# A change to a kernel

A Trainium2 kernel in raw Bass. Each change is traced through the code before it is run; then its result is given, and at the end why.

## The inputs

From the reference program:

~~~python
kernel_name = 'mk_gnn_preln_d4_gnn_r8_c9e156'
~~~

The reference program's inputs, by name, type and shape:

~~~text
x: float32 [6250, 64]
src: int32 [206250]
dst: int32 [206250]
edge_attr_8: float32 [206250, 8]
edge_type_16: int32 [206250]
edge_weight: float32 [206250]
L0_gnn_basis_msg_wt: float32 [64, 64, 16]
L0_gnn_basis_msg_bias: float32 [64, 16]
L0_gnn_basis_self_wt: float32 [64, 64, 16]
L0_gnn_basis_self_bias: float32 [64, 16]
L0_gnn_lin_comb: float32 [1, 16]
L1_gnn_weight: float32 [16, 64, 64]
L3_gnn_W_src: float32 [64, 64]
L3_gnn_b_src: float32 [64]
L3_gnn_W_tgt: float32 [64, 64]
L3_gnn_b_tgt: float32 [64]
L3_gnn_W_edge: float32 [64, 8]
L3_gnn_b_edge: float32 [64]
L3_gnn_W1: float32 [64, 192]
L3_gnn_b1: float32 [64]
L3_gnn_W2: float32 [32, 64]
L3_gnn_b2: float32 [32]
L3_gnn_W3: float32 [1, 32]
L3_gnn_b3: float32 [1]
~~~

## The kernel

This version passes the check below. Parts that the changes do not touch are left out, as marked.

~~~python
from contextlib import ExitStack
import concourse.bass as bass
from concourse import mybir
F32 = mybir.dt.float32
I32 = mybir.dt.int32
I16 = mybir.dt.int16
ALU = mybir.AluOpType
ACT = mybir.ActivationFunctionType
AX = mybir.AxisListType
P = 128
LN_EPS = 1e-5
L2_EPS = 1e-12
NEG_SLOPE = 0.01
G = 8
R = 4
def gnn_kernel(nc, x, src, dst, edge_attr, etype, eweight, msg_wt, msg_b, self_wt, self_b, lin, rel_w,
               W_src, b_src, W_tgt, b_tgt, W_edge, b_edge, W1, b1, W2, b2, W3, b3, out):
    N, D = x.shape
    E = src.shape[0]
    EA = edge_attr.shape[1]
    NREL = rel_w.shape[0]
    NBASE = msg_wt.shape[2]
    H2 = W2.shape[0]
    NODE_BLOCKS = -(-N // P)
    BG = 4
    NJ = -(-NODE_BLOCKS // BG)
    NB = NJ * BG
    NP = NB * P
    TILES = -(-E // P)
    assert NJ % 2 == 1 and NJ >= 5
    NC = -(-(TILES + NODE_BLOCKS - 1) // P)
    STEPS = NC * P
    assert STEPS % (G * R) == 0 and D == 64 and G * EA == 64 and H2 == 32
    NG = STEPS // G
    PAD_DST = NODE_BLOCKS * P - 1
    assert PAD_DST >= N
    DA = D + 1
    NH = 3
    assert NC % 2 == 1 and NC >= 5
    assert NB * P + P < 2 ** 15
    LN_SPLIT = 2 * BG
    RW = (4 + EA) * P + 1
    NT = G
    ACC_ROWS = NP + P
    EDGE = 2
    with ExitStack() as ctx:
        def sb(name, shape, dt=F32):
            return ctx.enter_context(nc.sbuf_tensor(name, shape, dt))
        def sem(name):
            return ctx.enter_context(nc.semaphore(name))
        def dram(name, shape, dt=F32):
            return nc.dram_tensor(name, shape, dt).ap()
        rec_d = dram("rec_d", (STEPS, RW), I32)
        start_d = dram("start_d", (STEPS,))
        blk_d = dram("blk_d", (STEPS,), I32)
        rel_d = dram("rel_d", (STEPS, P), I16)
        attr_s = dram("attr_s", (NG, P, G * EA))
        tab0 = dram("tab0", (NP, D))
        tab1 = dram("tab1", (NP, NREL * D))
        acc_d = [[dram(f"acc_d{m}_{t}", (ACC_ROWS, D)) for t in range(NT)] for m in range(NH)]
        src_d = dram("src_d", (STEPS, P), I16)
        tab3 = dram("tab3", (NP, 2 * D))
        X = sb("X", [P, NB * D])
        H = sb("H", [P, NB * DA])
        TMP = sb("TMP", [P, NB * D])
        AG = sb("AG", [P, NB * D])
        Xv = X[:].rearrange("p (b f) -> p b f", f=D)
        Hv = H[:].rearrange("p (b f) -> p b f", f=DA)[:, :, 0:D]
        Hone = H[:].rearrange("p (b f) -> p b f", f=DA)[:, :, D:DA]
        TMPv = TMP[:].rearrange("p (b f) -> p b f", f=D)
        AGv = AG[:].rearrange("p (b f) -> p b f", f=D)
        s1 = sb("s1", [P, NB])
        s2 = sb("s2", [P, NB])
        s3 = sb("s3", [P, NB])
        srcT = sb("srcT", [P, STEPS], I32)
        rowT = sb("rowT", [P, STEPS], I32)
        relT = sb("relT", [P, STEPS])
        wT = sb("wT", [P, STEPS])
        blkR = sb("blkR", [1, STEPS], I32)
        idx = sb("idx", [P, R, G], I32)
        gat = sb("gat", [P, R, G * 2 * D])
        S = sb("S", [P, 2, G, P])
        ST = sb("ST", [P, 2, G, P])
        attrG = sb("attrG", [P, R, G * EA])
# ... lines 85 to 94 left out
        TO = sb("TO", [P, BG * NREL * D])
        HS = sb("HS", [P, 2, BG * DA])
        HT = sb("HT", [DA, 2, BG * P])
# ... lines 98 to 107 left out
        WR = sb("WR", [D, NREL * D])
# ... lines 109 to 111 left out
        be = sb("be", [D, 1])
# ... lines 113 to 140 left out
        blkf = sb("blkf", [P, 1])
        blki = sb("blki", [P, 1], I32)
        fld = gat[:, 2, 0:4 * P]
        fld16 = gat[:, 2, 4 * P:5 * P].bitcast(I16).rearrange("p (t e) -> p t e", t=2)
        eo = gat[:, 3, :]
        ps = [ctx.enter_context(nc.psum_tensor(f"ps{i}", [P, 512], F32)) for i in range(8)]
        SEMS = """src_rows gathers_begun turns_begun zero_ok pool_const const_ok edges_in lin_in w_in w0_ok rel_in mlp_in mlp_const mlp_T mlp_Tc
            mlp_mm mlp_c web_in rec_out attr_out start_out start_in base_mm tcol_ok stair_f
            stair_T stair_e stair_out tiles_ok blk_in stair_done dve stair_d x_in ln_var ln_std ln_ok hs_ok
            hT_ps ht_ok proj_ps proj_mv nrm_in nrm_out tabs_zero hop_go hop_ST hop_M msg_ps msg_ok sum_ps rows_ok dup_ok sum_mv idx_ok mm_ok S_ok acc_ok
            esc_ok ST_ok aT_ps aT_ok pre_ps pre_ok h1_ps h1_sb h1_ok h2_ps h2_sb h2_ok e_ps ge_ok pass_ok out_in
            """.split()
        sems = {n: sem(n) for n in SEMS}
        gather_ok = [sem(f"gather_ok{r}") for r in range(R)]
        scat_ok = [sem(f"scat_ok{h}") for h in range(2)]
        rows_in = [sem(f"rows_in{r}") for r in range(R)]
        attr_in = [sem(f"attr_in{r}") for r in range(R)]
        tab_out = [sem(f"tab_out{h}") for h in range(2)]
        stair_g = [sem(f"stair_g{h}") for h in range(2)]
        sum_in = [sem(f"sum_in{h}") for h in range(2)]
        block = ctx.enter_context(nc.Block())
        s_ = sems
        FULL = E // STEPS
        REST = E - FULL * STEPS
        NFULL = N // P
        PZ = next(u for u in range(1, 64) if ACC_ROWS % (P * u) == 0 and ACC_ROWS // (P * u) <= G)
        NREST = N - NFULL * P
        TF = E // P
        EREST = (E - TF * P) * EA
        assert 0 < EREST and STEPS - TF - 1 <= P and P * EA <= 2 * G * D
        def wait(eng, semaphore, value):
            if not isinstance(value, int) or value > 0:
                eng.wait_ge(semaphore, value)
        def turns(eng, n, body):
            body(0)
            with eng.Fori(1, n - 1) as i:
                body(i)
            body(n - 1)
        def column_turns(eng, body):
            body(0, 0)
            with eng.Fori(0, (NC - 3) // 2) as i:
                for h in range(2):
                    body(i * 2 + (h + 1), 1 - h)
            body(NC - 2, 1)
            body(NC - 1, 0)
        @block.sync
        def _(sp):
# ... lines 188 to 197 left out
            sp.dma_start(linB[:], lin.to_broadcast([DA, NBASE])).then_inc(s_["w_in"], 16)
            sp.dma_start(WR[:].rearrange("i (r o) -> i r o", r=NREL), rel_w.rearrange("r i o -> i r o")).then_inc(s_["rel_in"], 16)
            col = lambda a: a.rearrange("(p u) -> p u", u=1)
            sp.wait_ge(s_["zero_ok"], 2)
# ... lines 202 to 221 left out
            sp.dma_start(rec_d.rearrange("(p c) j -> p c j", c=NC)[:, :, RW - 1:RW], q[:].bitcast(I32).rearrange("p (c u) -> p c u", u=1),
                         allow_slow_non_contiguous=True).then_inc(s_["rec_out"], 16)
            sp.wait_ge(s_["start_out"], 16)
            sp.dma_start(startB, start_d.rearrange("(u s) -> u s", u=1).to_broadcast([P, STEPS])).then_inc(s_["start_in"], 16)
            def tables(n, tab, width):
                hb = BG // 2
                def group(j):
                    for h in range(2):
                        sp.wait_ge(s_["proj_mv"], (n * NJ + j) * BG + (h + 1) * hb)
                        if not isinstance(j, int):
                            sp.sem_inc(s_["turns_begun"], 1)
                        sp.dma_start(tab.rearrange("(p b) f -> p b f", p=P)[:, bass.ds(j * BG + h * hb, hb), :],
                                     TO[:, h * hb * width:(h + 1) * hb * width].rearrange("p (b f) -> p b f", f=width)).then_inc(tab_out[h], 16)
                turns(sp, NJ, group)
            tables(0, tab0, D)
            with sp.Fori(0, NC) as c:
                sp.wait_ge(s_["stair_f"], c + 1)
                sp.dma_start(rel_d[bass.ds(c * P, P), :], fld16[:, 1, :]).then_inc(s_["stair_out"], 16)
                sp.dma_start(src_d[bass.ds(c * P, P), :], fld16[:, 0, :]).then_inc(s_["stair_out"], 16)
                sp.dma_start(blk_d[bass.ds(c * P, P)].rearrange("(p u) -> p u", u=1), blki[:]).then_inc(s_["stair_out"], 16)
                sp.wait_ge(s_["stair_e"], c + 1)
                sp.dma_start(attr_s[bass.ds(c * (P // G), P // G), :, :].rearrange("g p m -> p g m"),
# ... lines 244 to 252 left out
            for m in range(NH):
                for t in range(NT):
                    sp.wait_ge(s_["mm_ok"], R + 1 + (m * NT + t) * ((NG - 2 * R) // (NH * NT)))
                    sp.dma_start(acc_d[m][t].rearrange("(p u b) f -> p u (b f)", p=P, u=PZ),
                                 pre[:, 0, 0:ACC_ROWS * D // (P * PZ)].rearrange("p (v w) -> p v w", v=1).to_broadcast([P, PZ, ACC_ROWS * D // (P * PZ)])).then_inc(s_["tabs_zero"], 16)
            tables(1, tab1, NREL * D)
            for m in range(NH):
                sp.wait_ge(s_["hop_go"], 2 * m + 1)
                def rows(i):
                    for r in range(R):
                        g = i * R + r
                        wait(sp, s_["hop_M"], m * NG + g - R + 1)
                        for t, tab in enumerate((rel_d, src_d)):
                            sp.dma_start(raw[:, r, t, :], tab[bass.ds(g * G, G), :].rearrange("(u k) e -> u (k e)", u=1)
                                         .to_broadcast([P, G * P])).then_inc(rows_in[r], 16)
                turns(sp, NG // R, rows)
                for h in range(2):
                    sp.wait_ge(scat_ok[h], (m + 1) * NG * 16 * (G // 2))
                sp.wait_ge(s_["hop_go"], 2 * m + 2)
                for t in range(NT):
                    if t >= 2:
                        sp.wait_ge(s_["sum_mv"], m * NT + t - 1)
                    sp.dma_start((TMPv, TO[:, 0:NB * D].rearrange("p (b f) -> p b f", f=D))[t % 2],
                                 acc_d[m][t][0:NP, :].rearrange("(p b) f -> p b f", p=P)).then_inc(sum_in[t % 2], 16)
            tables(2, tab3, 2 * D)
            sp.wait_ge(s_["proj_mv"], 3 * NJ * BG)
            def edge_rows(i):
                for r in range(R):
                    g = i * R + r
                    wait(sp, s_["ST_ok"], g - R + 1)
                    sp.dma_start(raw[:, r, 0, :], rel_d[bass.ds(g * G, G), :].rearrange("(u k) e -> u (k e)", u=1)
                                 .to_broadcast([P, G * P])).then_inc(rows_in[r], 16)
                    wait(sp, s_["aT_ps"], g - R + 1)
                    sp.dma_start(attrG[:, r, :], attr_s[bass.ds(g, 1), :, :].rearrange("g p m -> (g p) m")).then_inc(attr_in[r], 16)
            for h in range(2):
                sp.wait_ge(tab_out[h], 48 * NJ)
            turns(sp, NG // R, edge_rows)
            sp.wait_ge(s_["pass_ok"], 1)
            sp.dma_start(out[0:NFULL * P, :].rearrange("(b p) f -> p b f", p=P), Xv[:, 0:NFULL, :]).then_inc(s_["out_in"], 16)
            sp.dma_start(out[NFULL * P:N, :], Xv[0:NREST, NFULL, :]).then_inc(s_["out_in"], 16)
            sp.wait_ge(s_["out_in"], 32)
        @block.gpsimd
        def _(pool):
# ... lines 296 to 306 left out
            def records(c, h):
                pool.wait_ge(s_["tcol_ok"], c + 1)
                if not isinstance(c, int):
                    pool.sem_inc(s_["gathers_begun"], 1)
                pool.indirect_dma_start(rec_buf[h][:, 0:RW].bitcast(I32), None, rec_d,
                                        bass.IndirectOffsetOnAxis(ap=tcol[:, h:h + 1], axis=0)).then_inc(stair_g[h], 16)
            column_turns(pool, records)
            def gathers(n, table, width):
                with pool.Fori(0, NG // R) as i:
                    for r in range(R):
                        pool.wait_ge(s_["idx_ok"], i * R + n * NG + r + 1)
                        pool.sem_inc(s_["gathers_begun"], 1)
                        for k in range(G):
                            pool.indirect_dma_start(gat[:, r, k * width:(k + 1) * width], None, table,
                                                    bass.IndirectOffsetOnAxis(ap=idx[:, r, k:k + 1], axis=0)).then_inc(gather_ok[r], 16)
            for h in range(2):
                pool.wait_ge(tab_out[h], 16 * NJ)
            pool.wait_ge(s_["attr_out"], 16 * NC)
            gathers(0, tab0, D)
            for h in range(2):
                pool.wait_ge(tab_out[h], 32 * NJ)
            gathers(1, tab1.rearrange("n (r f) -> (n r) f", f=D), D)
            pool.wait_ge(s_["tabs_zero"], 16 * NH * NT)
            for m in range(NH):
                def scatters(i):
                    for r in range(R):
# ... lines 333 to 336 left out
                        for k in range(G):
                            if k % (G // 2) == 0:
                                h = k // (G // 2)
                                wait(pool, scat_ok[h], (m * NG + g) * 16 * (G // 2))
                                if not isinstance(g, int):
                                    pool.sem_inc(s_["gathers_begun"], 1)
                            pool.indirect_dma_start(acc_d[m][k], bass.IndirectOffsetOnAxis(ap=idx[:, r, k:k + 1], axis=0),
                                                    gat[:, r, k * D:(k + 1) * D], None, compute_op=ALU.add).then_inc(scat_ok[k // (G // 2)], 16)
                turns(pool, NG // R, scatters)
            for h in range(2):
                pool.wait_ge(tab_out[h], 48 * NJ)
            gathers(EDGE, tab3, 2 * D)
        @block.scalar
        def _(act):
            parts = [0]
            def std(b0, b1):
                parts[0] += 1
                act.wait_ge(s_["ln_var"], parts[0])
                act.activation(s3[:, b0:b1], s2[:, b0:b1], ACT.Sqrt).then_inc(s_["ln_std"], 1)
            std(0, LN_SPLIT)
            std(LN_SPLIT, NB)
            act.wait_ge(s_["mlp_T"], 1)
            act.copy(W1t[:], ps[0][0:D, 0:4 * D]).then_inc(s_["mlp_Tc"], 1)
            act.copy(W2t[:], ps[1][:, 0:2 * H2])
            act.copy(W3t[:], ps[1][0:2 * H2, P:P + 2]).then_inc(s_["mlp_Tc"], 2)
            act.wait_ge(s_["mlp_mm"], 1)
            act.wait_ge(s_["zero_ok"], 2)
            act.copy(W4[:], ps[2][0:DA, 0:4 * D]).then_inc(s_["mlp_c"], 1)
            act.activation(b1c[:], ps[3][:, 0:1], ACT.Identity, bias=b1s[:, 0:1]).then_inc(s_["mlp_c"], 1)
            act.copy(We[:], ps[3][0:EA, D:2 * D]).then_inc(s_["mlp_c"], 1)
            def turn(n, ln_parts):
                def stage(j, q):
                    wait(act, s_["hT_ps"], n * NJ + j - 1)
                    act.copy(HS[:, q, :], H[:, bass.ds(j * (BG * DA), BG * DA)]).then_inc(s_["hs_ok"], 1)
                    act.wait_ge(s_["hT_ps"], n * NJ + j + 1)
                    wait(act, s_["proj_ps"], (n * NJ + j - 1) * BG)
                    act.copy(HT[:, q, :], ps[q][0:DA, :]).then_inc(s_["ht_ok"], 1)
                def move(j):
                    for b in range(BG):
                        if b % 2 == 0:
                            wait(act, tab_out[b // 2], (n * NJ + j) * 16)
                        act.wait_ge(s_["proj_ps"], (n * NJ + j) * BG + b + 1)
                        bank = 2 + 2 * (b % 2)
                        block_cols = bass.ds(j * (BG * D) + b * D, D)
                        if n == 0:
                            act.copy(TO[:, b * D:(b + 1) * D], ps[bank][:, 0:D])
                            ins = act.copy(AG[:, block_cols], ps[bank][:, D:2 * D])
                        elif n == 1:
                            act.copy(TO[:, b * NREL * D:b * NREL * D + 512], ps[bank][:])
                            ins = act.copy(TO[:, b * NREL * D + 512:(b + 1) * NREL * D], ps[bank + 1][:])
                        else:
                            act.copy(TO[:, b * 2 * D:(b + 1) * 2 * D], ps[bank][:, 0:2 * D])
                            act.copy(TMP[:, block_cols], ps[bank][:, 2 * D:3 * D])
                            ins = act.copy(AG[:, block_cols], ps[bank][:, 3 * D:4 * D])
                        ins.then_inc(s_["proj_mv"], 1)
                act.wait_ge(s_["ln_ok"], ln_parts - 1)
                stage(0, 0)
                stage(1, 1)
                move(0)
                if n > 0:
                    std(LN_SPLIT, NB)
                act.wait_ge(s_["ln_ok"], ln_parts)
                stage(2, 0)
                move(1)
                with act.Fori(1, (NJ - 1) // 2) as i:
                    for h in range(2):
                        stage(i * 2 + (h + 1), 1 - h)
                        move(i * 2 + h)
                move(NJ - 1)
            turn(0, 2)
            def attributes(c):
                act.wait_ge(s_["stair_T"], c + 1)
                wait(act, s_["attr_out"], c * 16)
                for hb in range(2):
                    o = eo.rearrange("p (s a) -> p a s", a=EA)[:, 4 * hb:4 * hb + 4, :]
                    ins = act.copy(o, ps[5 + hb][:].rearrange("p (a s) -> p a s", a=4))
                ins.then_inc(s_["stair_e"], 1)
            turns(act, NC, attributes)
            def indices(n, table):
                with act.Fori(0, NG // R) as i:
                    for r in range(R):
                        act.wait_ge(s_["mm_ok"], i * R + n * NG + r + 1)
                        act.copy(idx[:, r, :], table[:, bass.ds(i * (R * G) + r * G, G)]).then_inc(s_["idx_ok"], 1)
            act.wait_ge(s_["stair_done"], 1)
            indices(0, srcT)
            act.wait_ge(s_["nrm_in"], 1)
            act.activation(s3[:], s2[:], ACT.Sqrt).then_inc(s_["nrm_out"], 1)
            std(0, LN_SPLIT)
            turn(1, 4)
            indices(1, rowT)
            std(0, NB)
            for m in range(NH):
                def out_rows(i):
                    for r in range(R):
                        g = i * R + r
                        act.wait_ge(s_["sum_ps"], m * NG + g + 1)
                        for h in range(2):
                            wait(act, scat_ok[h], (m * NG + g - R + 1) * 16 * (G // 2))
                        act.copy(idx[:, r, :], rowT[:, bass.ds(g * G, G)])
                        act.copy(gat[:, r, 0:G * D], ps[2 + r % 2][:]).then_inc(s_["rows_ok"], 1)
                turns(act, NG // R, out_rows)
            std(0, LN_SPLIT)
            turn(2, 7)
            for r in range(R):
                act.wait_ge(s_["mm_ok"], EDGE * NG + r + 1)
                act.copy(idx[:, r, :], srcT[:, r * G:(r + 1) * G]).then_inc(s_["idx_ok"], 1)
            def attr_turn(g, h):
                act.wait_ge(s_["aT_ps"], g + 1)
                act.copy(attrT[:, h, :], ps[5 * h][0:G * EA, 0:P]).then_inc(s_["aT_ok"], 1)
            def edges(i):
                for r in range(R):
# ... lines 448 to 457 left out
                    act.wait_ge(s_["mm_ok"], g + (EDGE * NG + R))
                    act.copy(idx[:, q, :], srcT[:, bass.ds((g + (R - 1)) * G, G)]).then_inc(s_["idx_ok"], 1)
            attr_turn(0, 0)
            attr_turn(1, 1)
            turns(act, NG // R, edges)
        @block.tensor
        def _(pe):
# ... lines 465 to 472 left out
            pe.transpose(ps[2][0:DA, 2 * D:3 * D], At[:], ident[0:D, 0:D]).then_inc(s_["mlp_T"], 1)
            pe.wait_ge(s_["mlp_Tc"], 3)
            pe.matmul(ps[2][0:DA, D:2 * D], As[:], W1t[:, 0:D], start=True, stop=True)
            pe.matmul(ps[2][0:DA, 3 * D:4 * D], At[:], W1t[:, D:2 * D], start=True, stop=True)
            pe.matmul(ps[3][:, 0:1], W1t[:, 2 * D:4 * D], be[:], start=True, stop=True)
            pe.matmul(ps[3][0:EA, D:2 * D], Ae[:], W1t[:, 2 * D:3 * D], start=True, stop=True).then_inc(s_["mlp_mm"], 1)
            pe.wait_ge(s_["base_mm"], 1)
            pe.matmul(ps[7][:, 0:1], lower[:], tot[:], start=True, stop=True).then_inc(s_["base_mm"], 1)
            def project(n, w, width, k):
                def turn(j, q):
                    pe.wait_ge(s_["hs_ok"], n * NJ + j + 1)
                    wait(pe, s_["ht_ok"], n * NJ + j - 1)
                    for b in range(BG):
                        ins = pe.transpose(ps[q][0:DA, b * P:(b + 1) * P], HS[:, q, b * DA:(b + 1) * DA], ident[:])
                    ins.then_inc(s_["hT_ps"], 1)
                def products(j, q):
                    pe.wait_ge(s_["ht_ok"], n * NJ + j + 1)
                    for b in range(BG):
                        bank = 2 + 2 * (b % 2)
                        wait(pe, s_["proj_mv"], (n * NJ + j) * BG + b - 1)
                        for w0 in range(0, width, 512):
                            c = min(512, width - w0)
                            ins = pe.matmul(ps[bank + w0 // 512][:, 0:c], HT[0:k, q, b * P:(b + 1) * P], w[0:k, w0:w0 + c],
                                            start=True, stop=True)
                        ins.then_inc(s_["proj_ps"], 1)
                turn(0, 0)
                for j in (0, 1):
                    turn(j + 1, 1 - j)
                    products(j, j)
                with pe.Fori(1, (NJ - 1) // 2) as i:
                    for h in range(2):
                        turn(i * 2 + (h + 1), 1 - h)
                        products(i * 2 + h, h)
                products(NJ - 1, 0)
            def segment(n):
                def groups(i):
                    for r in range(R):
                        pe.wait_ge(gather_ok[r], i * (16 * G) + (n * (NG // R) + 1) * 16 * G)
                        pe.wait_ge(s_["S_ok"], i * R + n * NG + r + 1)
                        wait(pe, s_["acc_ok"], (i * R + n * NG + r - 1) * G)
                        for k in range(G):
                            ins = pe.matmul(ps[6 + r % 2][:, k * D:(k + 1) * D], S[:, r % 2, k, :], gat[:, r, k * D:(k + 1) * D],
                                            start=True, stop=True)
                        ins.then_inc(s_["mm_ok"], 1)
                turns(pe, NG // R, groups)
            pe.wait_ge(s_["mlp_c"], 3)
            pe.wait_ge(s_["w0_ok"], 1)
            project(0, W0, 2 * D, DA)
            pe.wait_ge(s_["proj_mv"], NJ * BG)
            def columns(c, h):
                pe.wait_ge(s_["stair_f"], c + 1)
                for f in range(4):
                    src_ap = fld[:, f * P:(f + 1) * P] if f != 2 else rec_buf[h][:, 2 * P:3 * P]
                    pe.transpose(ps[4][:, f * P:(f + 1) * P], src_ap, ident[:])
                wait(pe, s_["stair_e"], c)
                for a in range(EA):
                    ins = pe.transpose(ps[5 + a // 4][:, (a % 4) * P:(a % 4 + 1) * P],
                                       rec_buf[h][:, 4 * P:(4 + EA) * P].rearrange("p (e a) -> p a e", a=EA)[:, a, :], ident[:])
                ins.then_inc(s_["stair_T"], 1)
            column_turns(pe, columns)
            pe.wait_ge(s_["stair_e"], NC)
# ... lines 534 to 538 left out
            regs = [pe.alloc_register(f"pe_blk{k}") for k in range(G)]
            def spread(bank, g, h, attributes):
                pe.reg_load(regs, blkR[0:1, bass.ds(g * G, G)])
                cols = [pe.snap(x_, min_val=0, max_val=(NODE_BLOCKS - 1) * D) for x_ in regs]
                if attributes:
                    pe.matmul(ps[bank][:], attrT[:, h, :], Web[:].rearrange("p k f -> p (k f)"), start=True, stop=True)
                for k in range(G):
                    ins = pe.matmul(ps[bank][:, k * D:(k + 1) * D], ST[:, h, k, :], AG[:, bass.ds(cols[k], D)],
                                    start=not attributes, stop=True, skip_group_check=attributes)
                return ins
            for m in range(NH):
                def spread_next(g, h):
                    pe.wait_ge(s_["hop_ST"], m * NG + g + 1)
                    spread(h, g, h, False).then_inc(s_["msg_ps"], 1)
                def hops(i):
                    for r in range(R):
                        g, h = i * R + r, r % 2
                        if not (isinstance(g, int) and g == NG - 1):
                            spread_next(g + 1, 1 - h)
                        pe.wait_ge(s_["msg_ok"], m * NG + g + 1)
                        wait(pe, s_["rows_ok"], m * NG + g - 1)
                        for k in range(G):
                            ins = pe.matmul(ps[2 + h][:, k * D:(k + 1) * D], S[:, h, k, :], pre[:, h, k * D:(k + 1) * D],
                                            start=True, stop=True)
                        ins.then_inc(s_["sum_ps"], 1)
                spread_next(0, 0)
                turns(pe, NG // R, hops)
            project(2, W4, 4 * D, DA)
            pe.wait_ge(s_["web_in"], 16 * G)
            def attr_turn(g, i, r):
                pe.wait_ge(attr_in[r], (i + 1) * 16)
                if not isinstance(g, int):
                    pe.sem_inc(s_["turns_begun"], 1)
                pe.transpose(ps[5 * (r % 2)][0:G * EA, 0:P], attrG[:, r, :], ident[:]).then_inc(s_["aT_ps"], 1)
            def first_layer(g, h):
                pe.wait_ge(s_["ST_ok"], g + 1)
                pe.wait_ge(s_["aT_ok"], g + 1)
                spread(1, g, h, True).then_inc(s_["pre_ps"], 1)
            def third_layer(g):
                pe.wait_ge(s_["h2_ok"], g + 1)
                for k in range(G // 2):
                    ins = pe.matmul(ps[4][:, 2 * k:2 * k + 2], h2r[:, k * P:(k + 1) * P], W3t[:], start=True, stop=True)
                ins.then_inc(s_["e_ps"], 1)
            def segment_edges(g, r):
                h = r % 2
                pe.wait_ge(s_["ge_ok"], g + 1)
                pe.wait_ge(s_["acc_ok"], (EDGE * NG + g - 1) * G)
                for k in range(G):
                    ins = pe.matmul(ps[6 + h][:, k * D:(k + 1) * D], S[:, h, k, :], gat[:, r, k * 2 * D:k * 2 * D + D],
                                    start=True, stop=True)
                ins.then_inc(s_["mm_ok"], 1)
            def edges(i):
                for r in range(R):
# ... lines 592 to 596 left out
                    for k in range(G // 2):
                        ins = pe.transpose(ps[2][:, k * P:(k + 1) * P], pre[:, 0, k * P:(k + 1) * P], ident[:])
                    ins.then_inc(s_["h1_ps"], 1)
                    if not (isinstance(g, int) and g == 0):
                        third_layer(g - 1)
                    if not last:
                        first_layer(g + 1, (r + 1) % 2)
                    pe.wait_ge(s_["h1_ok"], g + 1)
                    pe.matmul(ps[3][0:2 * H2, :], W2t[:], h1r[:], start=True, stop=True).then_inc(s_["h2_ps"], 1)
                    if not (isinstance(g, int) and g == 0):
                        segment_edges(g - 1, (r - 1) % R)
# ... lines 608 to 614 left out
        def _(dve):
            steps = [0]
            def chain(ins):
                steps[0] += 1
                ins.then_inc(s_["dve"], 1)
                dve.wait_ge(s_["dve"], steps[0])
            def wide(a):
                return a[:].rearrange("p (b u) -> p b u", u=1).to_broadcast([P, NB, D])
# ... lines 623 to 641 left out
            def layernorm(*bounds):
                for b0, b1 in zip(bounds, bounds[1:]):
                    parts[0] += 1
                    xb, hb, tb = Xv[:, b0:b1], Hv[:, b0:b1], TMPv[:, b0:b1]
                    t1, t2, t3 = s1[:, b0:b1], s2[:, b0:b1], s3[:, b0:b1]
                    per_row = t1.rearrange("p (b u) -> p b u", u=1).to_broadcast([P, b1 - b0, D])
                    chain(dve.tensor_reduce(t1, xb, AX.X, ALU.add))
                    chain(dve.tensor_scalar(t1, t1, 1.0 / D, None, ALU.mult))
                    chain(dve.tensor_tensor(hb, xb, per_row, ALU.subtract))
                    chain(dve.tensor_tensor(tb, hb, hb, ALU.mult))
                    chain(dve.tensor_reduce(t2, tb, AX.X, ALU.add))
                    chain(dve.tensor_scalar(t2, t2, 1.0 / D, LN_EPS, ALU.mult, ALU.add))
                    dve.sem_inc(s_["ln_var"], 1)
                    dve.wait_ge(s_["ln_std"], parts[0])
                    chain(dve.reciprocal(t1, t3))
                    chain(dve.scalar_tensor_tensor(hb, hb, 0.0, per_row, ALU.max, ALU.mult))
                    dve.sem_inc(s_["ln_ok"], 1)
# ... lines 659 to 700 left out
            def tiles_of(c, h):
                dve.tensor_copy(tcol[:, h:h + 1], tile_i[:, bass.ds(c, 1)]).then_inc(s_["tcol_ok"], 1)
            def columns(c, h):
                if not (isinstance(c, int) and c == NC - 1):
                    tiles_of(c + 1, 1 - h)
                rec = rec_buf[h][:].bitcast(I32)
                dve.wait_ge(stair_g[h], (c + 2 - h) * 8)
                wait(dve, s_["stair_out"], c * 48)
                dve.tensor_tensor(blkf[:], rec_buf[h][:, RW - 1:RW], stepN[:, bass.ds(c, 1)], ALU.add)
                dve.tensor_copy(fld[:, 0:P], rec[:, 0:P])
# ... lines 711 to 716 left out
                dve.scalar_tensor_tensor(fld[:, 3 * P:4 * P], fld[:, 0:P], float(NREL), fld[:, 3 * P:4 * P],
                                         ALU.mult, ALU.add).then_inc(s_["stair_d"], 1)
                dve.wait_ge(s_["stair_d"], c * 3 + 2)
                dve.tensor_scalar(fld16[:, 1, :], fld[:, P:2 * P], nblk[:, 0:1], None, ALU.add)
                dve.tensor_scalar(fld[:, P:2 * P], fld[:, P:2 * P], nblk[:, 0:1], None, ALU.add).then_inc(s_["stair_f"], 1)
                dve.wait_ge(s_["stair_T"], c + 1)
                dve.tensor_copy(srcT[:, bass.ds(c * P, P)], ps[4][:, 0:P])
                dve.tensor_copy(relT[:, bass.ds(c * P, P)], ps[4][:, P:2 * P])
                dve.tensor_copy(wT[:, bass.ds(c * P, P)], ps[4][:, 2 * P:3 * P])
                dve.tensor_copy(rowT[:, bass.ds(c * P, P)], ps[4][:, 3 * P:4 * P]).then_inc(s_["stair_d"], 1)
                dve.wait_ge(s_["stair_d"], c * 3 + 3)
            tiles_of(0, 0)
            column_turns(dve, columns)
            dve.sem_inc(s_["stair_done"], 1)
            def steps_of(t, g, width=P):
                return t[:, bass.ds(g * G, G)].rearrange("p (k u) -> p k u", u=1).to_broadcast([P, G, width])
            def steps_of1(t):
                return t[:].rearrange("p (k u) -> p k u", u=1).to_broadcast([P, G, D])
            nview = iotaN[:].rearrange("p (u n) -> p u n", u=1).to_broadcast([P, G, P])
            def one_hot(n, g, h):
                wait(dve, s_["mm_ok"], n * NG + g + (R - 1))
                dve.tensor_tensor(S[:, h, :, :], steps_of(relT, g), nview, ALU.is_equal).then_inc(s_["S_ok"], 1)
            regs = [dve.alloc_register(f"dve_blk{k}") for k in range(G)]
            def accumulate(n, i, r, acc):
                dve.reg_load(regs, blkR[0:1, bass.ds(i * (R * G) + r * G, G)])
                cols = [dve.snap(x_, min_val=0, max_val=(NODE_BLOCKS - 1) * D) for x_ in regs]
                dve.wait_ge(s_["mm_ok"], i * R + (n * NG + r + R + 1))
                for k in range(G):
                    if isinstance(i, int) and n == 0 and (i * R + r) * G + k < 2:
                        pass
                    else:
                        dve.wait_ge(s_["acc_ok"], i * (R * G) + ((n * NG + r) * G + k - 1))
                    a = (acc, TMP)[k % 2][:, bass.ds(cols[k], D)]
                    dve.tensor_tensor(a, a, ps[6 + r % 2][:, k * D:(k + 1) * D], ALU.add).then_inc(s_["acc_ok"], 1)
            def finish(n, acc):
                dve.wait_ge(s_["acc_ok"], (n + 1) * NG * G)
                chain(dve.tensor_tensor(acc[:], acc[:], TMP[:], ALU.add))
            def message_pass(n, acc):
                chain(dve.memset(TMP[:], 0.0))
                one_hot(n, 0, 0)
                def groups(i):
                    for r in range(R):
                        g = i * R + r
                        if not (isinstance(g, int) and g == NG - 1):
                            one_hot(n, g + 1, (r + 1) % 2)
                        accumulate(n, i, r, acc)
                turns(dve, NG // R, groups)
                finish(n, acc)
# ... lines 765 to 776 left out
            layernorm(0, NB)
            dve.wait_ge(s_["tabs_zero"], 16 * NH * NT)
            chain(dve.tensor_copy(AGv, Hv))
            mask = lower[:].rearrange("p (u n) -> p u n", u=1).to_broadcast([P, G, P])
            for m in range(NH):
                dve.sem_inc(s_["hop_go"], 1)
                def spreader(g, i, r):
                    dve.wait_ge(rows_in[r], (m * (NG // R) + i + 1) * 32)
                    dve.tensor_scalar(ST[:, r % 2, :, :].rearrange("p k e -> p (k e)"), raw[:, r, 0, :], iotaP[:, 0:1], None,
                                      ALU.is_equal).then_inc(s_["hop_ST"], 1)
                def same_src(g, r):
                    wait(dve, s_["sum_ps"], m * NG + g - 1)
                    dve.tensor_tensor(S[:, r % 2, :, :], raw[:, r, 1, :].rearrange("p (k e) -> p k e", k=G), steps_of(srcT, g),
                                      ALU.is_equal).then_inc(s_["hop_M"], 1)
                def targets(g, h):
                    dve.wait_ge(s_["hop_M"], g + 1)
                    wait(dve, s_["dup_ok"], g * 4)
                    later = TMP[:, 0:G * P].rearrange("p (k e) -> p k e", k=G)
                    dve.tensor_tensor(later, S[:, h, :, :], mask, ALU.mult).then_inc(s_["dup_ok"], 1)
                    dve.tensor_scalar(away[:], srcT[:, bass.ds(g * G, G)], -1.0, junkP[:, 0:1], ALU.mult, ALU.add)
                    dve.wait_ge(s_["dup_ok"], g * 4 + 1)
                    dve.tensor_reduce(dups[:], later, AX.X, ALU.add).then_inc(s_["dup_ok"], 1)
                    dve.wait_ge(s_["dup_ok"], g * 4 + 2)
                    dve.scalar_tensor_tensor(away[:], dups[:], 0.5, away[:], ALU.is_gt, ALU.mult).then_inc(s_["dup_ok"], 1)
                    dve.wait_ge(s_["dup_ok"], g * 4 + 3)
                    dve.tensor_tensor(rowT[:, bass.ds(g * G, G)], away[:], srcT[:, bass.ds(g * G, G)], ALU.add).then_inc(s_["dup_ok"], 1)
                def weighted(g, r):
                    dve.wait_ge(s_["msg_ps"], m * NG + g + 1)
                    dve.tensor_tensor(pre[:, r % 2, :].rearrange("p (k f) -> p k f", f=D),
                                      ps[r % 2][:].rearrange("p (k f) -> p k f", f=D),
                                      steps_of(wT, g, D), ALU.mult).then_inc(s_["msg_ok"], 1)
                def ahead(g, r):
                    same_src(g, r)
                    if m == 0:
                        targets(g, r % 2)
                    weighted(g, r)
                def groups(i):
                    for r in range(R):
                        g = i * R + r
                        if not (isinstance(g, int) and g == NG - 1):
                            ahead(g + 1, (r + 1) % R)
                        if not (isinstance(g, int) and g >= NG - 2):
                            spreader(g + 2, i if r < R - 2 else i + 1, (r + 2) % R)
                spreader(0, 0, 0)
                ahead(0, 0)
                spreader(1, 0, 1)
                turns(dve, NG // R, groups)
                dve.wait_ge(s_["sum_ps"], (m + 1) * NG)
                dve.sem_inc(s_["hop_go"], 1)
                for t in range(NT):
                    dve.wait_ge(sum_in[t % 2], (m * (NT // 2) + t // 2 + 1) * 16)
                    part = (TMP[:], TO[:, 0:NB * D])[t % 2]
                    if t == 0:
                        chain(dve.tensor_copy(AG[:], part))
                    else:
                        chain(dve.tensor_tensor(AG[:], AG[:], part, ALU.add))
                    dve.sem_inc(s_["sum_mv"], 1)
                chain(dve.tensor_tensor(Hv, Hv, AGv, ALU.add))
            chain(dve.scalar_tensor_tensor(Xv, Hv, 0.25, Xv, ALU.mult, ALU.add))
            layernorm(0, LN_SPLIT, NB)
            def spreader(g, i, r):
                dve.wait_ge(rows_in[r], NH * (NG // R) * 32 + (i + 1) * 16)
                dve.tensor_scalar(ST[:, r % 2, :, :].rearrange("p k e -> p (k e)"), raw[:, r, 0, :], iotaP[:, 0:1], None,
                                  ALU.is_equal).then_inc(s_["ST_ok"], 1)
            def rows_of(r, part):
                return gat[:, r, :].rearrange("p (k f) -> p k f", f=2 * D)[:, :, part * D:(part + 1) * D]
            def first_layer(g, i, r):
                dve.wait_ge(s_["pre_ps"], g + 1)
                dve.wait_ge(gather_ok[r], i * (16 * G) + (EDGE * (NG // R) + 1) * 16 * G)
                dve.tensor_tensor(pre[:, 0, :].rearrange("p (k f) -> p k f", f=D), ps[1][:].rearrange("p (k f) -> p k f", f=D),
                                  rows_of(r, 1), ALU.add).then_inc(s_["pre_ok"], 1)
            def scale(g, r):
                dve.wait_ge(s_["e_ps"], g + 1)
                dve.tensor_scalar(esc[:], ps[4][:, 0:G], b3c[:, 0:1], 0.0, ALU.add, ALU.max).then_inc(s_["esc_ok"], 1)
                dve.wait_ge(s_["esc_ok"], g + 1)
                dve.tensor_tensor(rows_of(r, 0), rows_of(r, 0), steps_of1(esc), ALU.mult).then_inc(s_["ge_ok"], 1)
# ... lines 853 to 877 left out
_INS = ['x', 'src', 'dst', 'edge_attr_8', 'edge_type_16', 'edge_weight', 'L0_gnn_basis_msg_wt', 'L0_gnn_basis_msg_bias',
# ... lines 879 to 881 left out
def kernel(**inputs):
# ... lines 883 to 888 left out
    for name in _INS:
        a = _np.ascontiguousarray(inputs[name])
        arrays[f"in_{name}_dram"] = a
        args.append(nc.dram_tensor(f"in_{name}_dram", a.shape, _mybir.dt.from_np(a.dtype), kind="ExternalInput").ap())
    o = nc.dram_tensor("out_0_dram", inputs['x'].shape, _mybir.dt.float32, kind="ExternalOutput").ap()
# ... lines 894 to 897 left out
~~~

## The check

Each version is built for the chip and then run in the instruction-level simulator with its race detector on. The run must end, and the outputs must be finite and agree with the reference within bounds. A version can fail by a data race, a semaphore race, a deadlock, NaN or inf, wrong values, a read of memory that it has not written, or a refusal by the build. The simulator fills memory that was never written with NaN and refuses most reads of bytes that still belong to an earlier tile. The race detector takes semaphore waits and drains, with what follows from them, as order. Queue order serves between TensorE's matmuls and transposes, except in the row-tile case below; on another engine it does not order a compute instruction's write after an earlier compute instruction's read, whatever the distance. It also counts as data races, when nothing orders them, two engines on one PSUM bank and 32-partition quadrant, reads included; two matmuls from different row tiles of one tiling mode into one bank and quadrant; and two Pool instructions in which different Q7 cores both read or both write the same 16 partitions, the cores being counted from each operand's start partition. A wait on an engine's compute instruction covers its earlier compute instructions. Most reads of SBUF or PSUM bytes last written under another tensor's name are refused, padding included.

## Change 1, to the kernel above

~~~diff
--- before.py
+++ after.py
@@ -38,7 +38,7 @@
     NH = 3
     assert NC % 2 == 1 and NC >= 5
     assert NB * P + P < 2 ** 15
-    LN_SPLIT = 2 * BG
+    LN_SPLIT = 3 * BG
     RW = (4 + EA) * P + 1
     NT = G
     ACC_ROWS = NP + P
@@ -62,8 +62,9 @@
         tab3 = dram("tab3", (NP, 2 * D))
         X = sb("X", [P, NB * D])
         H = sb("H", [P, NB * DA])
-        TMP = sb("TMP", [P, NB * D])
-        AG = sb("AG", [P, NB * D])
+        pair = sb("pair", [P, 2, NB * D])
+        TMP = pair[:, 0, :]
+        AG = pair[:, 1, :]
         Xv = X[:].rearrange("p (b f) -> p b f", f=D)
         Hv = H[:].rearrange("p (b f) -> p b f", f=DA)[:, :, 0:D]
         Hone = H[:].rearrange("p (b f) -> p b f", f=DA)[:, :, D:DA]
@@ -156,8 +157,10 @@
         rows_in = [sem(f"rows_in{r}") for r in range(R)]
         attr_in = [sem(f"attr_in{r}") for r in range(R)]
         tab_out = [sem(f"tab_out{h}") for h in range(2)]
+        def sum_buf(t):
+            return AG if t == 0 else (TMP, gat[:].rearrange("p r f -> p (r f)")[:, 0:NB * D])[t % 2]
         stair_g = [sem(f"stair_g{h}") for h in range(2)]
-        sum_in = [sem(f"sum_in{h}") for h in range(2)]
+        sum_in = [sem(f"sum_in{h}") for h in range(3)]
         block = ctx.enter_context(nc.Block())
         s_ = sems
         FULL = E // STEPS
@@ -270,10 +273,10 @@
                     sp.wait_ge(scat_ok[h], (m + 1) * NG * 16 * (G // 2))
                 sp.wait_ge(s_["hop_go"], 2 * m + 2)
                 for t in range(NT):
-                    if t >= 2:
-                        sp.wait_ge(s_["sum_mv"], m * NT + t - 1)
-                    sp.dma_start((TMPv, TO[:, 0:NB * D].rearrange("p (b f) -> p b f", f=D))[t % 2],
-                                 acc_d[m][t][0:NP, :].rearrange("(p b) f -> p b f", p=P)).then_inc(sum_in[t % 2], 16)
+                    if t >= 3:
+                        sp.wait_ge(s_["sum_mv"], m * (NT - 1) + t - 2)
+                    sp.dma_start(sum_buf(t).rearrange("p (b f) -> p b f", f=D),
+                                 acc_d[m][t][0:NP, :].rearrange("(p b) f -> p b f", p=P)).then_inc(sum_in[min(t, 1 + t % 2)], 16)
             tables(2, tab3, 2 * D)
             sp.wait_ge(s_["proj_mv"], 3 * NJ * BG)
             def edge_rows(i):
@@ -368,40 +371,61 @@
                 def stage(j, q):
                     wait(act, s_["hT_ps"], n * NJ + j - 1)
                     act.copy(HS[:, q, :], H[:, bass.ds(j * (BG * DA), BG * DA)]).then_inc(s_["hs_ok"], 1)
+                def stationary(j, q):
                     act.wait_ge(s_["hT_ps"], n * NJ + j + 1)
                     wait(act, s_["proj_ps"], (n * NJ + j - 1) * BG)
                     act.copy(HT[:, q, :], ps[q][0:DA, :]).then_inc(s_["ht_ok"], 1)
+                def move_pair(j, u):
+                    wait(act, tab_out[u], (n * NJ + j) * 16)
+                    if n == 1:
+                        for b in (2 * u, 2 * u + 1):
+                            act.wait_ge(s_["proj_ps"], (n * NJ + j) * BG + b + 1)
+                            if isinstance(j, int) and j * BG + b >= NODE_BLOCKS:
+                                act.sem_inc(s_["proj_mv"], 1)
+                                continue
+                            for w in range(2):
+                                ins = act.copy(TO[:, b * NREL * D + w * 512:b * NREL * D + (w + 1) * 512], ps[2 + 2 * (b % 2) + w][:])
+                            ins.then_inc(s_["proj_mv"], 1)
+                        return
+                    act.wait_ge(s_["proj_ps"], (n * NJ + j) * BG + 2 * u + 2)
+                    two = ps[2 + u][:, 0:2 * width].rearrange("p (b f) -> p b f", b=2)
+                    cols = bass.ds(j * (BG * D) + 2 * u * D, 2 * D)
+                    tw = width // 2
+                    act.copy(TO[:, 2 * u * tw:2 * (u + 1) * tw].rearrange("p (b f) -> p b f", b=2), two[:, :, 0:tw])
+                    if n == 0:
+                        ins = act.copy(AG[:, cols].rearrange("p (b f) -> p b f", b=2), two[:, :, tw:2 * tw])
+                    else:
+                        for t in range(2):
+                            ins = act.copy(pair[:, t, cols].rearrange("p (b f) -> p b f", b=2), two[:, :, tw + t * D:tw + (t + 1) * D])
+                    ins.then_inc(s_["proj_mv"], 2)
                 def move(j):
-                    for b in range(BG):
-                        if b % 2 == 0:
-                            wait(act, tab_out[b // 2], (n * NJ + j) * 16)
-                        act.wait_ge(s_["proj_ps"], (n * NJ + j) * BG + b + 1)
-                        bank = 2 + 2 * (b % 2)
-                        block_cols = bass.ds(j * (BG * D) + b * D, D)
-                        if n == 0:
-                            act.copy(TO[:, b * D:(b + 1) * D], ps[bank][:, 0:D])
-                            ins = act.copy(AG[:, block_cols], ps[bank][:, D:2 * D])
-                        elif n == 1:
-                            act.copy(TO[:, b * NREL * D:b * NREL * D + 512], ps[bank][:])
-                            ins = act.copy(TO[:, b * NREL * D + 512:(b + 1) * NREL * D], ps[bank + 1][:])
-                        else:
-                            act.copy(TO[:, b * 2 * D:(b + 1) * 2 * D], ps[bank][:, 0:2 * D])
-                            act.copy(TMP[:, block_cols], ps[bank][:, 2 * D:3 * D])
-                            ins = act.copy(AG[:, block_cols], ps[bank][:, 3 * D:4 * D])
-                        ins.then_inc(s_["proj_mv"], 1)
+                    move_pair(j, 0)
+                    move_pair(j, 1)
+                width = (2 * D, NREL * D, 4 * D)[n]
                 act.wait_ge(s_["ln_ok"], ln_parts - 1)
                 stage(0, 0)
                 stage(1, 1)
-                move(0)
+                stationary(0, 0)
+                stationary(1, 1)
+                stage(2, 0)
+                move_pair(0, 0)
                 if n > 0:
                     std(LN_SPLIT, NB)
+                move_pair(0, 1)
+                stationary(2, 0)
                 act.wait_ge(s_["ln_ok"], ln_parts)
-                stage(2, 0)
+                stage(3, 1)
                 move(1)
-                with act.Fori(1, (NJ - 1) // 2) as i:
+                stationary(3, 1)
+                stage(4, 0)
+                move(2)
+                with act.Fori(1, (NJ - 3) // 2) as i:
                     for h in range(2):
-                        stage(i * 2 + (h + 1), 1 - h)
-                        move(i * 2 + h)
+                        stationary(i * 2 + (h + 2), h)
+                        stage(i * 2 + (h + 3), 1 - h)
+                        move(i * 2 + (h + 1))
+                stationary(NJ - 1, 0)
+                move(NJ - 2)
                 move(NJ - 1)
             turn(0, 2)
             def attributes(c):
@@ -488,12 +512,19 @@
                 def products(j, q):
                     pe.wait_ge(s_["ht_ok"], n * NJ + j + 1)
                     for b in range(BG):
-                        bank = 2 + 2 * (b % 2)
-                        wait(pe, s_["proj_mv"], (n * NJ + j) * BG + b - 1)
-                        for w0 in range(0, width, 512):
-                            c = min(512, width - w0)
-                            ins = pe.matmul(ps[bank + w0 // 512][:, 0:c], HT[0:k, q, b * P:(b + 1) * P], w[0:k, w0:w0 + c],
-                                            start=True, stop=True)
+                        if width <= 256:
+                            bank, c0 = 2 + b // 2, (b % 2) * width
+                            if b % 2 == 0:
+                                wait(pe, s_["proj_mv"], (n * NJ + j) * BG + b - 2)
+                            ins = pe.matmul(ps[bank][:, c0:c0 + width], HT[0:k, q, b * P:(b + 1) * P], w[0:k, :], start=True, stop=True)
+                        elif isinstance(j, int) and j * BG + b >= NODE_BLOCKS:
+                            pe.sem_inc(s_["proj_ps"], 1)
+                            continue
+                        else:
+                            wait(pe, s_["proj_mv"], (n * NJ + j) * BG + b - 1)
+                            for w0 in range(0, width, 512):
+                                ins = pe.matmul(ps[2 + 2 * (b % 2) + w0 // 512][:], HT[0:k, q, b * P:(b + 1) * P], w[0:k, w0:w0 + 512],
+                                                start=True, stop=True)
                         ins.then_inc(s_["proj_ps"], 1)
                 turn(0, 0)
                 for j in (0, 1):
@@ -823,13 +854,12 @@
                 turns(dve, NG // R, groups)
                 dve.wait_ge(s_["sum_ps"], (m + 1) * NG)
                 dve.sem_inc(s_["hop_go"], 1)
-                for t in range(NT):
-                    dve.wait_ge(sum_in[t % 2], (m * (NT // 2) + t // 2 + 1) * 16)
-                    part = (TMP[:], TO[:, 0:NB * D])[t % 2]
-                    if t == 0:
-                        chain(dve.tensor_copy(AG[:], part))
-                    else:
-                        chain(dve.tensor_tensor(AG[:], AG[:], part, ALU.add))
+                dve.wait_ge(sum_in[0], (m + 1) * 16)
+                for t in range(1, NT):
+                    buf = 1 + t % 2
+                    loads = (NT - 1, NT // 2 - 1, NT // 2)[buf]
+                    dve.wait_ge(sum_in[buf], (m * loads + (t + 1) // 2 if buf == 2 else m * loads + t // 2) * 16)
+                    chain(dve.tensor_tensor(AG[:], AG[:], sum_buf(t), ALU.add))
                     dve.sem_inc(s_["sum_mv"], 1)
                 chain(dve.tensor_tensor(Hv, Hv, AGv, ALU.add))
             chain(dve.scalar_tensor_tensor(Xv, Hv, 0.25, Xv, ALU.mult, ALU.add))
~~~

### Trace

1. Hunks in order.
 - `LN_SPLIT` goes from 8 to 12 blocks.
 - `TMP` and `AG` become the halves of one tensor `pair`.
 - `sum_buf(t)` is new: AG for t = 0, otherwise TMP (even t) or the first NB*D columns of `gat` (odd t). `sum_in` grows to three semaphores.
 - Sync's sum loop: the `sum_mv` threshold, destination and semaphore index `min(t, 1 + t % 2)` change.
 - ScalarE's `turn`: `stage` is split into `stage` and `stationary`, `move` into two `move_pair`, the order is skewed, and pad blocks are skipped for n = 1.
 - TensorE's `products`: narrow widths pack two blocks per bank (banks 2, 3); pad blocks for n = 1 only do `pe.sem_inc`.
 - VectorE's sum loop: waits on `sum_in[0]`, then for t = 1..7 on `sum_in[buf]`.

2. `pair`: is the geometry unchanged? `TMP = pair[:, 0, :]` and `AG = pair[:, 1, :]` are [P, NB*D], unit step inside a partition, the same bytes in total. Partition comes from dim 0 and offsets such as `bass.ds(cols[k], D)` stay on the free axis. Legal.

3. `LN_SPLIT = 12`: `stage(2, 0)` reads blocks 8..11 of H and now sits before the wait for `ln_parts`. The first layernorm part covers blocks 0..11, and `ln_ok >= ln_parts - 1` precedes it. For n = 2, `move_pair(0, u)` writes TMP blocks 0..3 while the second part uses TMP from block 12. The ranges are disjoint.

4. ScalarE's skewed order against TensorE's, first trips (n = 0). `stage(0,0)`, `stage(1,1)` give `hs_ok` 2; TensorE runs `turn(0)`, `turn(1)`, so `hT_ps` is 2. `stationary(0)` and `stationary(1)` give `ht_ok` 2, `stage(2)` needs `hT_ps >= 1`. `products(0)` fills `proj_ps` to 4, `move(0)` drains, and `stationary(2)` needs `hT_ps >= 3` (`turn(2)` follows `products(0)`) and `proj_ps >= 4`. `stage(3)` precedes `move(1)`, so `turn(3)` is not starved after `products(1)`.
 Loop: i = 1..(NJ-5)/2 runs stationary 4..NJ-2, stage 5..NJ-1, move 3..NJ-3; the tail does stationary NJ-1 and moves NJ-2, NJ-1. Every index occurs once. No cycle here.

5. Packed banks. For j = 1, b = 0 waits `proj_mv >= 2`, so the first pair of j = 0 has left bank 2; b = 2 waits `proj_mv >= 4`, so bank 3 is empty. ScalarE reads only after `proj_ps` reaches 4j + 2u + 2, both blocks of the bank. Each matmul is a group of its own, so the second one's `start=True` clears only status bits; the Trainium skill's PSUM page says data is kept. Bank 3 after the hops: ScalarE's last `out_rows` reads precede its `stage(0,0)`, whose `hs_ok` TensorE awaits. That ordering closes it.

6. Pad blocks for n = 1: `pe.sem_inc(s_["proj_ps"], 1)` directly follows a matmul that is still in flight when block b-1 is real. The PSUM page says an increment on a sequencer instruction is not a completion signal. So for NODE_BLOCKS not a multiple of 4, ScalarE's `proj_ps` wait for the last real block could be met by that increment. Whether this arises depends on N and on how `sem_inc` is carried out. It stays a possible semaphore race, in the n = 1 turn.

7. Sum loop, sync side, m = 0, evaluating `sum_in[min(t, 1 + t % 2)]`:
 - t = 0: min(0, 1) = 0, AG.
 - t = 1: min(1, 2) = 1, gat.
 - t = 2: min(2, 1) = 1, TMP.
 - t = 3: min(3, 2) = 2, gat.
 - t = 4, 5, 6, 7: 1, 2, 1, 2.
 So `sum_in[1]` gets t = 1, 2, 4, 6 (four loads) and `sum_in[2]` gets t = 3, 5, 7 (three).

8. Sum loop, VectorE side, m = 0: `dve.wait_ge(sum_in[0], 16)` is met by t = 0. At t = 1, `buf = 1 + t % 2` = 2, and the wait is `sum_in[2] >= (0 * 4 + 1) * 16 = 16`. Its `loads` tuple (7, 3, 4) likewise expects three loads on index 1 and four on index 2, the opposite of step 7.

9. Can anything else raise `sum_in[2]` to 16 before that wait? Only t = 3's DMA. Sync must first pass `sp.wait_ge(s_["sum_mv"], m * (NT - 1) + t - 2)`, which for m = 0, t = 3 is `sum_mv >= 1`. The sole increment, `dve.sem_inc(s_["sum_mv"], 1)`, follows the add for t = 1, behind VectorE's wait. VectorE waits for sync's t = 3 load and sync waits for VectorE's t = 1 add: a cycle on every schedule, independent of N and E.

10. Remaining places, briefly. Direct load into AG: VectorE waits `sum_ps >= (m + 1) * NG` before `hop_go`, and TensorE's later sum matmuls cover the earlier `spread` reads, so no reader of AG is left. Loads into `gat`: sync has waited for both `scat_ok` counts, so the scatters have read it. `gat` holds R*G*2*D = 4096 columns, and TO's NB*D slice was limited by BG*NREL*D. The left-out lines of `scatters`, `columns`, `edges` and `kernel` do not bear on step 9.

11. Weighing: the cycle of steps 7 to 9 is certain at the first hop's sums. The pad-block increment of step 6 comes earlier in time, yet it needs an N with padding and a sequencer increment that overtakes the matmul, so it is only possible. The forecast is a deadlock: VectorE on `sum_in[2]`, sync on `sum_mv`.

Verdict before the run: it deadlocks (chance of passing: 2 in 100).

### Result

The version failed with a semaphore race.

~~~text
SemaphoreRace: Activation (I-2666) waits for semaphore $140 proj_ps >= 100, which can be met by PE (I-3935) (incremented it to 100) and also by PE (I-3942) (incremented it to 102): on hardware the wait may pass after either.
~~~

## Trying a fix

Step 6: I-3942 to 102 is likely the pad `pe.sem_inc`, unordered after I-3935's 100. It must wait for earlier `proj_ps` increments. `act.sem_inc` has the same slip on `proj_mv`. Steps 7 to 9's hidden cycle needs odd loads on `sum_in[2]`.

~~~diff
--- before.py
+++ after.py
@@ -277,5 +277,5 @@
                         sp.wait_ge(s_["sum_mv"], m * (NT - 1) + t - 2)
                     sp.dma_start(sum_buf(t).rearrange("p (b f) -> p b f", f=D),
-                                 acc_d[m][t][0:NP, :].rearrange("(p b) f -> p b f", p=P)).then_inc(sum_in[min(t, 1 + t % 2)], 16)
+                                 acc_d[m][t][0:NP, :].rearrange("(p b) f -> p b f", p=P)).then_inc(sum_in[min(2 * t, 1 + t % 2)], 16)
             tables(2, tab3, 2 * D)
             sp.wait_ge(s_["proj_mv"], 3 * NJ * BG)
@@ -382,4 +382,5 @@
                             act.wait_ge(s_["proj_ps"], (n * NJ + j) * BG + b + 1)
                             if isinstance(j, int) and j * BG + b >= NODE_BLOCKS:
+                                act.wait_ge(s_["proj_mv"], (n * NJ + j) * BG + b)
                                 act.sem_inc(s_["proj_mv"], 1)
                                 continue
@@ -519,4 +520,5 @@
                             ins = pe.matmul(ps[bank][:, c0:c0 + width], HT[0:k, q, b * P:(b + 1) * P], w[0:k, :], start=True, stop=True)
                         elif isinstance(j, int) and j * BG + b >= NODE_BLOCKS:
+                            pe.wait_ge(s_["proj_ps"], (n * NJ + j) * BG + b)
                             pe.sem_inc(s_["proj_ps"], 1)
                             continue
~~~

Each pad increment now follows completion of every earlier increment of its semaphore, so it cannot stand in for an unfinished matmul or copy. The awaited counts come from the same engine's earlier instructions, so no cycle arises. The new index gives loads 0, 2, 1, 2, 1, 2, 1, 2, matching VectorE's three and four per hop. Left-out consumers of `TMP`, `AG` or `proj_mv` remain the risk, though a modest one. Chance of passing: 85 in 100.

The patched version passed the check.

The run confirms that the patched version has neither the race nor a hang at the sums; it was not run on a chip. The patch cures both faults. The three edits were run only together, so the run does not prove the `act.sem_inc` hunk alone. The waits give up TensorE's and ScalarE's running ahead at a pad block. The cause's "must" is too strong: the last real block's `then_inc` could carry the pads' count.

## Why change 1 failed

The deciding rule is in the Trainium skill's PSUM page: a semaphore operation on the sequencer waits only for earlier dispatch, so without a wait or an explicit drain before it, it signals no completion. By that page a chip could be harmed: ScalarE could read banks 4 and 5 while TensorE writes them (not run). Before the change, every block had a matmul of its own to carry its increment.

The hang's rule is that a wait needs an increment whose issuer can reach it without first needing the waiter to get past that same wait. Before the change, both sides used `t % 2` as index.

The trace in hindsight. Step 6 reached the faulty line but left it as "a possible semaphore race", and step 11 called it "only possible" and ranked the later deadlock above it. It treated padding as in doubt. The change itself adds `j * BG + b >= NODE_BLOCKS` branches, which would be dead without pad blocks, and the n = 1 turn runs before any hop. How `sem_inc` is carried out was also left open, although the PSUM page classes semaphore operations as sequencer instructions. Step 11 also asked for an increment that overtakes the matmul. In the run the values came in order, 100 and then 102, and the wait was refused because either increment could meet it.

Step 6 named the wait for the last real block. The reported wait, 100, is likely one block earlier. It also missed the twin `act.sem_inc(s_["proj_mv"], 1)`.

The deadlock of steps 7 to 9 recounts correctly. That the failing version would hang there was not run. The patched version lacks it: `sum_in[min(2 * t, 1 + t % 2)]` sends t = 1 to `sum_in[2]`.

Step 10's bound on TO's slice was idle, since `sum_buf` does not use TO. If NJ is 13, as the thresholds suggest, NB is 52 and the sums use 3328 of the 4096 columns of `gat`.

To carry over. When a change skips work but keeps its count with a bare `sem_inc` behind engine instructions, matmuls or copies alike, check whether that increment can meet a wait meant for an instruction still in flight. It is safe when it is ordered after that wait, or after the increments that the wait counts, as in the patch. Rank faults by where the program meets them first.
